# A change to a kernel

A Trainium2 kernel in raw Bass. Each change is traced through the code before it is run; then its result is given, and at the end why.

## The inputs

The reference program's inputs, by name, type and shape:

~~~text
x: float32 [64, 64, 1024]
cond_512: float32 [64, 128]
L0_cond_weights: float32 [4, 64, 64, 3]
L0_cond_biases: float32 [4, 64]
L0_cond_mod_w: float32 [4, 64, 128]
L0_cond_mod_b: float32 [4, 64]
L1_cond_weights: float32 [4, 64, 64, 3]
L1_cond_biases: float32 [4, 64]
L1_cond_mod_w: float32 [4, 64, 128]
L1_cond_mod_b: float32 [4, 64]
L2_cond_weights: float32 [4, 64, 64, 3]
L2_cond_biases: float32 [4, 64]
L2_cond_mod_w: float32 [4, 64, 128]
L2_cond_mod_b: float32 [4, 64]
L3_cond_weights: float32 [4, 64, 64, 3]
L3_cond_biases: float32 [4, 64]
L3_cond_mod_w: float32 [4, 64, 128]
L3_cond_mod_b: float32 [4, 64]
~~~

## The kernel

This version passes the check below. Parts that the changes do not touch are left out, as marked.

~~~python
from contextlib import ExitStack
import numpy as np
import concourse.bass as bass
from concourse import mybir
F32 = mybir.dt.float32
F32R = mybir.dt.float32r
ALU = mybir.AluOpType
ACT = mybir.ActivationFunctionType
IDENT = ACT.Identity
NB, C, L, SD = 64, 64, 1024, 128
NBLK, NLAY, K = 4, 4, 3
NL = NBLK * NLAY
SCALE = 1.0 / float(np.sqrt(C * K ** 2))
EPS = 1e-8
M = L // 2
XW = M + 1
ZPAD = 2
GS = 8
NG = NB // GS
NR = 3
QS = 4
STEPS = [(p % NG, p // NG) for p in range(NG * NBLK)]
NS = len(STEPS)
NN = NS * GS
NQ = NN // QS
V_LEAD, G_LEAD = 7, 4
V_LATE, G_LATE = {2: 1}, {1: 0}
NW = 2
FIRST_EDGES, EDGE_SLOT, EDGE_STEPS = 48, 4, (0, 3, 4, 7)
GATHER, APPLY = 1, 2
PARTS = (slice(2, 3), slice(0, 2), slice(3, 4))
NPART = len(PARTS)
BUILD = {36: 0, 40: 1}
BUILD_FIRST = {28: 0, 32: 1}
SQUARES, STYLE, DEMOD, NEWTON, TABLES, BIAS_U, BIAS_S, SPLIT_W, R_TAP0, R_TAP1, R_TAP2, SPLIT_R, RECIP = range(13)
SETUP_SLOTS = {16: (SQUARES, R_TAP0), 17: (STYLE,), 18: (DEMOD,), 19: (RECIP, R_TAP1), 20: (NEWTON,), 22: (R_TAP2,),
               23: (TABLES,), 24: (SPLIT_W,), 25: (BIAS_U, SPLIT_R), 26: (BIAS_S,)}
FIRST_BIAS = {8: BIAS_U, 10: BIAS_S}
OFF_MW, OFF_W1T, OFF_W2, OFF_WT, OFF_W1N, OFF_W0 = 0, 256, 448, 704, 1280, 1472
PACK = OFF_WT
WALL = OFF_W0 + 4 * C
YT, OT, ST = 0, 8 * C, 17 * C
NSET = 6 * C
SMALL = NB + 2 * NL + 7 * K + 2 * 8 * K
LT = {0: 0, 2: 1, 3: 2}
NJ = 7
ALLBLUR = [1, 6, 15, 20, 15, 6, 1]
ZP, OP, VG, EP = 0, 2, 4, 6
def blur_table():
    t = np.zeros((2 * C, NJ * K), np.float32)
    for half in range(2):
        for j in range(NJ):
            for c in range(K):
                i = 2 * j - 8 - half + 4 + c
                if -6 <= 2 * j - 8 - half <= 2 and 0 <= i < 7:
                    t[half * C:(half + 1) * C, j * K + c] = ALLBLUR[i] / 32.0
    return t
# ... lines 58 to 74 left out
def build(nc, x, ends, pack, taps, w3in, small, sets, out):
    ctx = ExitStack()
    with ctx:
        def sb(name, shape, dt=F32):
            return ctx.enter_context(nc.sbuf_tensor(name, shape, dt))
        def sem(name):
            return ctx.enter_context(nc.semaphore(name))
        ps = ctx.enter_context(nc.psum_tensor("ps", [128, 8, 512], F32))
# ... lines 83 to 97 left out
        tab = {n: sb(f"t_{n}", [128, NBLK, NB]) for n in names}
        Bk = sb("Bk", [128, NBLK + 1, NB])
        X = sb("X", [128, NR * GS, XW])
        xh = [sb(f"xh{i}", [128, XW + 1], F32R) for i in range(3)]
        xl = [sb(f"xl{i}", [128, XW + 1], F32R) for i in range(3)]
        zh = [sb(f"zh{i}", [128, M + 4], F32R) for i in range(2)]
        zl = [sb(f"zl{i}", [128, M + 4], F32R) for i in range(2)]
        w3q = sb("w3q", [128, 2, QS, C])
        w3h = sb("w3h", [128, 2, QS, C], F32R)
# ... lines 107 to 110 left out
        gp = sb("gp", [128, QS, 4, C])
        gh = [sb(f"gh{i}", [128, QS // 2, 8, C], F32R) for i in range(3)]
        gl = [sb(f"gl{i}", [128, QS // 2, 8, C], F32R) for i in range(3)]
        xr = sb("xr", [128, NB, 8])
        xe = sb("xe", [128, NB, 8])
# ... lines 116 to 122 left out
        LC = NLAY * C
        scr = sb("scr", [128, LC * (K + 6) + 2 * NJ * C + 8 * C])
        def xcols(lo, n):
            return scr[:, lo:lo + n]
# ... lines 127 to 130 left out
        bv = xcols(LC * (K + 5), 3 * NB)[0:C].rearrange("p (i b) -> p i b", i=3)
        rf = [xcols(LC * (K + 6) + i * NJ * C, NJ * C).rearrange("p (j c) -> p j c", j=NJ) for i in range(2)]
        etmp = xcols(LC * (K + 6) + 2 * NJ * C, 8 * C).rearrange("p (j c) -> p j c", j=8)
        rp = [rf[1], xcols(LC * (K + 6) + 2 * NJ * C, NJ * C).rearrange("p (j c) -> p j c", j=NJ)]
        styleT = misc[:, 0:NB]
        vec = misc[:, NB:NB + 2 * NL]
        coef = misc[:, NB + 2 * NL:NB + 2 * NL + 7 * K]
        ecoef = misc[:, NB + 2 * NL + 7 * K:SMALL].rearrange("p (i j t) -> p i j t", i=2, t=K)
        mwT = pk[:, :, OFF_MW:OFF_W1T].rearrange("p k (l c) -> p k l c", l=NLAY)
        w1T = pk[:, :, OFF_W1T:OFF_W2].rearrange("p k (t c) -> p k t c", t=K)
        w2f = pk[:, :, OFF_W2:OFF_WT].rearrange("p k (j c) -> p k j c", j=4)
        wT2 = pk[:, :, OFF_WT:OFF_W1N].rearrange("p k (l t c) -> p k l t c", l=3, t=K)
        wT = wT2[0:C]
        w1n = pk[:, :, OFF_W1N:OFF_W0].rearrange("p k (t c) -> p k t c", t=K)
        w0f = pk[:, :, OFF_W0:WALL].rearrange("p k (j c) -> p k j c", j=4)
        yt = pk[:, :, YT:YT + 8 * C].rearrange("p k (j c) -> p k j c", j=8)
        ot = pk[:, :, OT:OT + 8 * C].rearrange("p k (j c) -> p k j c", j=8)
        st_ = pk[:, :, ST:ST + NSET].rearrange("p k (j c) -> p k j c", j=6)
        s = {n: sem(f"s_{n}") for n in [
            "c_small", "w3in",
            "w2hi", "w0hi", "wl", "w2l", "w0l", "rp", "rf", "rhi", "rl", "rt", "S0", "wsq", "w2f", "wa", "w0f", "wb", "w3rest",
            "ws", "Sp", "sq", "Dp", "var", "rcp", "sqrt", "e2", "warm",
            "bv1", "bp1", "bv2", "bp2", "tabs",
            "z0",
            "xhi", "xlo", "conv0", "zhi", "zlo", "convg", "xnew",
            "xb", "oed", "ety", "eto",
            "w3q", "w3h", "w3l", "V", "vf", "vh", "vl", "G", "gp", "gh", "ghs", "glr", "gl",
            "xend", "xr", "xg", "zE", "zv", "ze", "yE", "yv", "ye", "sE", "sv", "se", "oE", "ov", "en",
            "eap",
            "dve_set", "chp"]}
        s_pack = [sem(f"s_pack{k}") for k in range(NBLK)]
        s_taps = [sem(f"s_taps{k}") for k in range(NBLK)]
        s_sets = [sem(f"s_sets{k}") for k in range(NBLK)]
        NP = NR * GS // 2
        s_in = [sem(f"s_in{i}") for i in range(NP)]
        s_out = [sem(f"s_out{i}") for i in range(NP)]
        def where(n):
            st, i = divmod(n, GS)
            g, k = STEPS[st]
            return st, k, g * GS + i, n % (NR * GS)
        def pair_of(n):
            return n // 2 % NP, n // (NR * GS) + 1
        def applied(st):
            return max(0, st - NG + 1)
        def v_at(n):
            if n in V_LATE or n in V_LATE.values():
                return (V_LATE[n] + V_LEAD) // QS if n in V_LATE else None
            q, i = divmod(n + V_LEAD, QS)
            return q if i == 0 and 0 <= q < NQ else None
        def g_at(n):
            if n in G_LATE or n in G_LATE.values():
                return (G_LATE[n] + G_LEAD) // QS if n in G_LATE else None
            q, i = divmod(n + G_LEAD, QS)
            return q if i == 0 and 0 <= q < NQ else None
        def edge_at(n):
            for k in range(NBLK):
                i = n - k * NB - (EDGE_SLOT if k else FIRST_EDGES)
                if i in EDGE_STEPS:
                    return k, EDGE_STEPS.index(i)
            return None, None
        def ends_at(n):
            for k in range(NBLK):
                if n == (k * NB + GATHER if k else FIRST_EDGES - 3):
                    return k
            return None
        def finished_at(n):
            first = (NBLK - 1) * NB
            start = first + EDGE_SLOT + EDGE_STEPS[-1] + 1
            done, at = [], first
            for i in range(start, n + 1):
                done = list(range(at, min(at + 4, i - 1, NN)))
                at += len(done)
            return done
        def loads_at(n):
            last = (NBLK - 1) * NB + NR * GS
            for m in (n + 10, n + 13):
                if m % GS == 0 and NR * GS <= m < NN and (m >= last) == (m == n + 10):
                    return range(m, m + GS, 2)
            return ()
        def setup_at(n):
            k, i = n // NB + 1, n % NB
            return (k, SETUP_SLOTS.get(i, ())) if k < NBLK else (None, ())
        def build_at(n):
            k, i = n // NB, n % NB
            at = [(0, BUILD_FIRST[n])] if n in BUILD_FIRST else []
            return at + ([(k + 1, BUILD[i])] if i in BUILD and k + 1 < NBLK else [])
        def sets_at(n):
            k, i = n // NB, n % NB
            if n == max(BUILD_FIRST) + 1:
                return 0
            return k + 1 if i == max(BUILD) + 1 and k + 1 < NBLK else None
        block = ctx.enter_context(nc.Block())
        @block.sync
        def _(sp):
            def load(n):
                p, use = pair_of(n)
                st, k, b, sl = where(n)
                if use > 1:
                    sp.wait_ge(s_out[p], 32 * (use - 1))
                    if where(n - NR * GS)[1] < NBLK - 1:
                        sp.wait_ge(s["xr"], st - NR + 1)
                if k >= 1:
                    q, made = pair_of(n - NB)
                    sp.wait_ge(s_out[q], 32 * made)
                src = out if k else x
                sp.dma_start(X[:, sl:sl + 2, :], src[b:b + 2].rearrange("b p m -> p b m")).then_inc(s_in[p], 16)
            def store(n):
                p, use = pair_of(n)
                st, k, b, sl = where(n)
                if k < NBLK - 1:
                    sp.wait_ge(s["xnew"], n + 1)
                else:
                    sp.wait_ge(s["oed"], b + 1)
                sp.dma_start(out[b], X[:, sl, :]).then_inc(s_out[p], 16)
            sp.dma_start(misc[:, :], small).then_inc(s["c_small"], 16)
            sp.dma_start(pk[0:C, 0, OFF_WT:OFF_W1N], taps[0, 0:C, 0:OFF_W1N - OFF_WT]).then_inc(s["wa"], 16)
            load(0)
            sp.dma_start(pk[:, 0, OFF_W0:WALL], taps[0, :, OFF_W0 - PACK:]).then_inc(s["w0f"], 16)
            sp.dma_start(pk[C:128, 0, OFF_WT:OFF_W1N], taps[0, C:128, 0:OFF_W1N - OFF_WT]).then_inc(s["wb"], 16)
            sp.dma_start(pk[:, 0, OFF_W1N:OFF_W0], taps[0, :, OFF_W1N - PACK:OFF_W0 - PACK]).then_inc(s["wb"], 16)
            for n in range(2, 2 * GS, 2):
                load(n)
            sp.dma_start(w3f[:, 1:, :, :].rearrange("p k j c -> p (k j c)"), w3in[:, 2 * C:]).then_inc(s["w3rest"], 16)
            for n in range(2 * GS, NR * GS, 2):
                load(n)
            for k in range(1, NBLK):
                sp.dma_start(pk[:, k, 0:PACK], pack[k]).then_inc(s_pack[k], 16)
                sp.dma_start(pk[:, k, PACK:WALL], taps[k]).then_inc(s_taps[k], 16)
                if k == 1:
                    sp.dma_start(xe[:, :, :], ends).then_inc(s["xend"], 16)
            for n in range(NN + 4):
                if n < NN and sets_at(n) is not None:
                    k = sets_at(n)
                    sp.wait_ge(s["eto"], k + 1)
                    sp.dma_start(pk[:, k, ST:ST + NSET], sets[k]).then_inc(s_sets[k], 16)
                if 1 <= n <= (NBLK - 1) * NB:
                    store(n - 1)
                for m in finished_at(n):
                    store(m)
                for m in loads_at(n):
                    load(m)
            for n in range(NN - NR * GS, NN, 2):
                p, use = pair_of(n)
                sp.wait_ge(s_out[p], 32 * use)
        @block.tensor
        def _(pe):
            fl = ps[:, EP:EP + 2, :].rearrange("p k n -> p (k n)")
            def twice(at, n, a, b, first=True, last=True):
                for h in range(2):
                    m = pe.matmul(fl[h * C:(h + 1) * C, at:at + n], a, b, start=first, stop=last, skip_group_check=True)
                return m
            def setup(k, stage):
                if stage == STYLE:
                    pe.wait_ge(s_pack[k], 16)
                    if k >= 1:
                        pe.wait_ge(s["bv2"], k)
                    if k >= 2:
                        pe.wait_ge(s["sv"], k)
                    for l in range(NLAY):
                        m = twice(l * NB, NB, mwT[:, k, l, :], styleT)
                    m.then_inc(s["Sp"], 1)
                elif stage == DEMOD:
                    pe.wait_ge(s["sq"], k + 1)
                    pe.wait_ge(s["ws"], k + 1)
                    if k >= 1:
                        pe.wait_ge(s["tabs"], k)
                    if k >= 2:
                        pe.wait_ge(s["ov"], k)
                    for l in range(NLAY):
                        m = twice(512 + l * NB, NB, wsum[:, 3 if l == 1 else LT[l], :], ssq[:, l, :])
                    m.then_inc(s["Dp"], 1)
                elif stage == BIAS_U:
# ... lines 303 to 318 left out
            setup(0, DEMOD)
            def products(out_ap, ah, al, bh, bl, first, last):
                pe.matmul(out_ap, ah, bh, start=first, stop=False, skip_group_check=True)
                pe.matmul(out_ap, ah, bl, start=False, stop=False, skip_group_check=True)
                return pe.matmul(out_ap, al, bh, start=False, stop=last, skip_group_check=True)
            def stacked(out_ap, ah, al, b, first, last):
                pe.matmul(out_ap, ah, b, start=first, stop=False, skip_group_check=True)
                return pe.matmul(out_ap, al, b, start=False, stop=last, skip_group_check=True)
            def conv0(n):
                k, b = where(n)[1], n % 2
                pe.wait_ge(s["xlo"], n + 1)
                if n % NB == 0:
                    pe.wait_ge(s["w0l"], k + 1)
                if n >= 2:
                    pe.wait_ge(s["zlo"], n - 1)
                for d in range(2):
                    w = slice(2 * d, 2 * d + 2)
                    m = products(ps[:, ZP + b, :], w0h[:, k % NW, w, :], w0l[:, k % NW, w, :],
                                 xh[n % 3][:, d:d + M], xl[n % 3][:, d:d + M], d == 0, d == 1)
                m.then_inc(s["conv0"], 1)
            def convg(n):
                q, i, b = n // QS, n % QS, n % 2
                pe.wait_ge(s["zlo"], n + 1)
                if i % 2 == 0:
                    pe.wait_ge(s["ghs"], 2 * q + 1 + i // 2)
                    pe.wait_ge(s["gl"], 2 * q + 1 + i // 2)
                if n >= 2:
                    pe.wait_ge(s["xnew"], n - 1)
                for j, d in enumerate((1, 0, -1, -2)):
                    c = slice(ZPAD + d, ZPAD + d + M)
                    m = products(ps[:, OP + b, :], gh[n // 2 % 3][:, n % 2, 2 * j:2 * j + 2, :], gl[n // 2 % 3][:, n % 2, 2 * j:2 * j + 2, :],
                                 zh[b][:, c], zl[b][:, c], j == 0, j == 3)
                m.then_inc(s["convg"], 1)
            def v_products(q):
                k = STEPS[q * QS // GS][1]
                pe.wait_ge(s["w3l"], q + 1)
                pe.wait_ge(s["wl"], k + 1)
                pe.wait_ge(s["w2l"], k + 1)
                if q >= 1:
                    pe.wait_ge(s["gp"], q)
                a = ps[:, VG, :].rearrange("p (o s c) -> p o s c", o=2, s=QS)
                b = ps[:, VG + 1, 0:QS * C].rearrange("p (s c) -> p s c", s=QS)
                for o, c, first in ((a[:, 0], slice(0, 2), True), (a[:, 1], slice(2, 4), False)):
                    products(o, w2h[:, k % NW, c, :], w2l[:, k % NW, c, :], w3h[:, 0], w3l[:, :, :], first, False)
                for o, c, first in ((a[:, 1], slice(0, 2), False), (b, slice(2, 4), True)):
                    m = stacked(o, w2d[:, k % NW, c, :], w2dl[:, k % NW, c, :], w3h[:, 1], first, True)
                m.then_inc(s["V"], 1)
            def g_products(q):
                k = STEPS[q * QS // GS][1]
                pe.wait_ge(s["vl"], q + 1)
                pe.wait_ge(s["rt"], k + 1)
                pe.wait_ge(s["rl"], k + 1)
                seen = set()
                for jw in range(NJ - 1):
                    for sg in range(4):
                        for o in range(3):
# ... lines 375 to 379 left out
                            if o < 2 and (jw, sg) != (0, 0):
                                m = products(ps[:, bank, at:at + QS * C],
                                             rh[:, k % NW, jw:jw + 2, :], rl[:, k % NW, jw:jw + 2, :],
                                             vh[:, o, :, :], vl[:, o, :, :], first, False)
                            else:
                                m = stacked(ps[:, bank, at:at + QS * C],
                                            rd[:, k % NW, jw:jw + 2, :], rdl[:, k % NW, jw:jw + 2, :],
                                            vh[:, o + 1, :, :], first, False)
                            seen.add(bank)
                m.then_inc(s["G"], 1)
            def edge(k, stage):
                started = min(NBLK, max(2, k + 1))
                if stage == 0:
                    pe.wait_ge(s["xg"], k + 1)
                    pe.wait_ge(s["bv2"], started)
                    o = ps[:, EP, 0:NB * 6].rearrange("p (s e c) -> p s e c", s=NB, e=2)
                    xv = xe[:, :, :].rearrange("p s (e c) -> p s e c", e=2)
                    for d in range(2):
# ... lines 398 to 458 left out
        def _(act):
# ... lines 460 to 462 left out
            def squares(k):
                act.activation(wsq[:, 0:3], wT[:, k], ACT.Square)
                if k == 0:
                    act.wait_ge(s_pack[0], 16)
                act.activation(wsq[:, 3], w1T[0:C, k], ACT.Square).then_inc(s["wsq"], 1)
            def w2hi(k):
                if k >= NW:
                    act.wait_ge(s["V"], (k - NW + 1) * NB // QS)
                act.activation(w2h[:, k % NW], w2f[:, k], ACT.Copy)
                for h in range(2):
                    ins = act.activation(w2d[h * C:(h + 1) * C, k % NW], w2f[0:C, k], ACT.Copy)
                ins.then_inc(s["w2hi"], 1)
            def w0hi(k):
                if k >= NW:
                    act.wait_ge(s["conv0"], (k - NW + 1) * NB)
                act.activation(w0h[:, k % NW], w0f[:, k], ACT.Copy).then_inc(s["w0hi"], 1)
            def rhi(k):
                act.wait_ge(s["rf"], k + 1)
                if k >= NW:
                    act.wait_ge(s["G"], (k - NW + 1) * NB // QS)
                act.activation(rh[:, k % NW, :, :], rf[0], ACT.Copy)
            def rdouble(k):
                for h in range(2):
                    ins = act.activation(rd[h * C:(h + 1) * C, k % NW], rf[0][0:C], ACT.Copy)
                ins.then_inc(s["rhi"], 1)
            def w2lows():
                act.wait_ge(s["w2l"], 1)
                for h in range(2):
                    ins = act.activation(w2dl[h * C:(h + 1) * C, 0], w2l[0:C, 0].bitcast(F32), ACT.Copy)
                ins.then_inc(s["wl"], 1)
            def rlows():
                act.wait_ge(s["rl"], 1)
                for h in range(2):
                    ins = act.activation(rdl[h * C:(h + 1) * C, 0], rl[0:C, 0].bitcast(F32), ACT.Copy)
                ins.then_inc(s["rt"], 1)
            def root(l, count):
                act.wait_ge(s["rcp"], count)
                act.activation(dall[:, l, :], tmp[:, l, :], ACT.Sqrt).then_inc(s["sqrt"], 1)
            def setup(k, stage):
# ... lines 502 to 510 left out
                elif stage == SPLIT_W:
                    rhi(k)
                    rdouble(k)
            def xhi(n):
                st, k, b, sl = where(n)
                act.wait_ge(s["S0"], k + 1)
                if k == 0:
                    p, use = pair_of(n)
                    act.wait_ge(s_in[p], 16 * use)
                else:
                    act.wait_ge(s["eap"], applied(st))
                if n >= 3:
                    act.wait_ge(s["conv0"], n - 2)
                act.activation(xh[n % 3][:, 0:XW], X[:, sl, :], ACT.Copy, scale=tab["S0"][:, k, b:b + 1]) \
                    .then_inc(s["xhi"], 1)
            def zhi(n):
                st, k, b, sl = where(n)
                act.wait_ge(s["conv0"], n + 1)
                act.wait_ge(s["bv2" if k else "bv1"], k + 1)
                if n >= 2:
                    act.wait_ge(s["convg"], n - 1)
                act.activation(zh[n % 2][:, ZPAD:ZPAD + M], ps[:, ZP + n % 2, :], IDENT,
                               bias=tab["bx"][:, k, b:b + 1]).then_inc(s["zhi"], 1)
            def xb(n):
                st, k, b, sl = where(n)
                act.wait_ge(s["xlo"], n + 1)
                act.activation(X[:, sl, :], X[:, sl, :], IDENT, bias=Bk[:, NBLK, b:b + 1]).then_inc(s["xb"], 1)
            def w3hi(q):
                act.wait_ge(s["w3q"], q + 1)
                if q >= 1:
                    act.wait_ge(s["V"], q)
                act.activation(w3h[:, :, :, :], w3q[:, :, :, :], ACT.Copy).then_inc(s["w3h"], 1)
            def vhi(q):
                act.wait_ge(s["vf"], q + 1)
                if q >= 1:
                    act.wait_ge(s["G"], q)
                act.activation(vh[:, 0:2, :, :], vf[:, 0:2, :, :], ACT.Copy)
                act.activation(vh[0:C, 2:4, :, :], vf[0:C, 1:3, :, :], ACT.Copy).then_inc(s["vh"], 1)
            def ghi(h):
                act.wait_ge(s["gp"], h // 2 + 1)
                if h >= 3:
                    act.wait_ge(s["convg"], 2 * (h - 2))
                src, dst = gp[:, 2 * (h % 2):2 * (h % 2) + 2, :, :], gh[h % 3]
                act.activation(dst[:, :, 0:8:2, :], src, ACT.Copy).then_inc(s["gh"], 1)
                act.activation(dst[C:128, :, 1:8:2, :], src[0:C], ACT.Copy)
                act.activation(dst[0:C, :, 1:6:2, :], src[C:128, :, 1:4, :], ACT.Copy).then_inc(s["ghs"], 1)
# ... lines 557 to 601 left out
        def _(dve):
            chain = [0]
            def link(ins):
                chain[0] += 1
                ins.then_inc(s["dve_set"], 1)
                dve.wait_ge(s["dve_set"], chain[0])
            def bc(a, n):
                return a.unsqueeze(2).broadcast_to([a.shape[0], a.shape[1], n])
            fl = ps[:, EP:EP + 2, :].rearrange("p k n -> p (k n)")
            def recip(l, count):
                dve.wait_ge(s["var"], max(1, count - NPART + 1))
                dve.reciprocal(tmp[:, l, :], var[:, l, :]).then_inc(s["rcp"], 1)
            def styles(k):
                dve.tensor_copy(tab["S0"][:, k, :], sall[:, 0, :]).then_inc(s["S0"], 1)
            def newton(l, count):
                dve.wait_ge(s["sqrt"], count)
                a, b, c = tmp[:, l, :], dall[:, l, :], var[:, l, :]
                link(dve.scalar_tensor_tensor(a, b, -0.5 * SCALE, b, ALU.mult, ALU.mult))
                link(dve.tensor_tensor(a, a, c, ALU.mult))
                link(dve.scalar_tensor_tensor(b, a, 1.5 * SCALE, b, ALU.add, ALU.mult))
            def setup(k, stage):
                T = {n: t[:, k, :] for n, t in tab.items()}
                mb, bi = vec[:, 4 * k:4 * k + 4], [vec[:, NL + 4 * k + l:NL + 4 * k + l + 1] for l in range(NLAY)]
                def ch(a):
                    return a.broadcast_to([128, NB])
                if stage == SQUARES:
                    dve.wait_ge(s["wsq"], k + 1)
                    link(dve.tensor_tensor(wsum, wsq[:, :, 0, :], wsq[:, :, 1, :], ALU.add))
                    dve.tensor_tensor(wsum, wsum, wsq[:, :, 2, :], ALU.add).then_inc(s["ws"], 1)
                elif stage == STYLE:
                    dve.wait_ge(s["Sp"], k + 1)
# ... lines 633 to 636 left out
                elif stage == DEMOD:
                    dve.wait_ge(s["Dp"], k + 1)
                    dve.tensor_scalar(var, fl[:, 512:512 + 4 * NB].rearrange("p (l b) -> p l b", l=NLAY),
                                      SCALE * SCALE, EPS, ALU.mult, ALU.add).then_inc(s["var"], 1)
                elif stage == RECIP:
                    recip(slice(0, NLAY), k + NPART)
# ... lines 643 to 652 left out
                    dve.tensor_copy(T["D3"], dall[:, 3, :])
# ... lines 654 to 660 left out
                elif stage in (R_TAP0, R_TAP1, R_TAP2):
# ... lines 662 to 665 left out
                    if t == 1:
                        link(dve.tensor_tensor(rf[0], rf[0], rf[1], ALU.add))
                    elif t == 2:
                        dve.tensor_tensor(rf[0], rf[0], rf[1], ALU.add).then_inc(s["rf"], 1)
                elif stage == SPLIT_W:
                    dve.wait_ge(s["w2hi"], k + 1)
# ... lines 672 to 674 left out
                    for h in range(2):
                        ins = dve.tensor_tensor(w2dl[h * C:(h + 1) * C, k % NW], w2f[0:C, k], w2h[0:C, k % NW].bitcast(F32), ALU.subtract)
                    ins.then_inc(s["wl"], 1)
                elif stage == SPLIT_R:
                    dve.wait_ge(s["rhi"], k + 1)
                    dve.tensor_tensor(rl[:, k % NW, :, :], rf[0], rh[:, k % NW, :, :].bitcast(F32), ALU.subtract).then_inc(s["rl"], 1)
                    for h in range(2):
                        ins = dve.tensor_tensor(rdl[h * C:(h + 1) * C, k % NW], rf[0][0:C],
                                                rh[0:C, k % NW].bitcast(F32), ALU.subtract)
                    ins.then_inc(s["rt"], 1)
                elif stage == BIAS_U:
                    dve.wait_ge(s["bp1"], k + 1)
                    if k >= 1:
                        dve.tensor_tensor(T["bx"], fl[:, NB:2 * NB], T["bz"], ALU.add)
                    link(dve.tensor_tensor(bv[:, 1, :], fl[0:C, 0:NB], T["E2"][0:C], ALU.mult))
                    dve.tensor_tensor(bv[:, 1, :], bv[:, 1, :], T["sbb"][0:C], ALU.add).then_inc(s["bv2"], 1)
                elif stage == BIAS_S:
                    dve.wait_ge(s["bp2"], k + 1)
                    link(dve.tensor_tensor(T["c3"], fl[:, 512:512 + NB], T["D3"], ALU.mult))
                    link(dve.tensor_tensor(beta, T["c3"], ch(bi[3]), ALU.add))
                    link(dve.tensor_scalar(T["c3"], T["c3"], -1.0, None, ALU.mult))
                    dve.tensor_tensor(Bk[:, k + 1, :], Bk[:, k, :], beta, ALU.add).then_inc(s["tabs"], 1)
            link(dve.memset(Bk[:, 0, :], 0.0))
            dve.wait_ge(s["c_small"], 16)
            dve.wait_ge(s_pack[0], 16)
            def xlo(n):
                st, k, b, sl = where(n)
                dve.wait_ge(s["xhi"], n + 1)
                dve.scalar_tensor_tensor(xl[n % 3][:, 0:XW], X[:, sl, :], tab["S0"][:, k, b:b + 1],
                                         xh[n % 3][:, 0:XW].bitcast(F32), ALU.mult, ALU.subtract).then_inc(s["xlo"], 1)
            def zlo(n):
                st, k, b, sl = where(n)
                dve.wait_ge(s["zhi"], n + 1)
                dve.scalar_tensor_tensor(zl[n % 2][:, ZPAD:ZPAD + M], ps[:, ZP + n % 2, :], tab["bx"][:, k, b:b + 1],
                                         zh[n % 2][:, ZPAD:ZPAD + M].bitcast(F32), ALU.add, ALU.subtract) \
                    .then_inc(s["zlo"], 1)
            def xnew(n):
                st, k, b, sl = where(n)
                dve.wait_ge(s["convg"], n + 1)
                if k == NBLK - 1:
                    dve.wait_ge(s["xb"], b + 1)
                dve.scalar_tensor_tensor(X[:, sl, 1:M], ps[:, OP + n % 2, 1:M], tab["D3"][:, k, b:b + 1], X[:, sl, 1:M],
                                         ALU.mult, ALU.add).then_inc(s["xnew"], 1)
            def vfull(q):
                st, k, b, sl = where(q * QS)
                dve.wait_ge(s["V"], q + 1)
                if q >= 1:
                    dve.wait_ge(s["vl"], q)
                e = tab["E1"][:, k, b:b + QS].unsqueeze(1).unsqueeze(3).broadcast_to([128, 3, QS, C])
                pv = ps[:, VG:VG + 2, :].rearrange("p k (o s c) -> p (k o) s c", s=QS, c=C)[:, 0:3]
                dve.tensor_tensor(vf[:, :, :, :], pv, e, ALU.mult).then_inc(s["vf"], 1)
            def vlo(q):
                dve.wait_ge(s["vh"], q + 1)
                hi = vh[:, :, :, :].bitcast(F32)
                dve.tensor_tensor(vh[C:128, 2:4], vf[0:C, 1:3], hi[0:C, 2:4], ALU.subtract)
                dve.tensor_tensor(vl[:, :, :, :], vf[:, 0:2], hi[:, 0:2], ALU.subtract).then_inc(s["vl"], 1)
            def gscale(q):
                st, k, b, sl = where(q * QS)
                dve.wait_ge(s["G"], q + 1)
                if q >= 1:
                    dve.wait_ge(s["ghs"], 2 * q)
                pg = ps[:, VG:VG + 2, :].rearrange("p k (o s c) -> p s (k o) c", s=QS, c=C)
                t1 = tab["T1"][:, k, b:b + QS].unsqueeze(2).unsqueeze(3).broadcast_to([128, QS, 4, C])
                dve.tensor_tensor(gp[:, :, :, :], pg, t1, ALU.mult).then_inc(s["gp"], 1)
            def glo(h):
                dve.wait_ge(s["gh"], h + 1)
                dst = gl[h % 3]
                dve.tensor_tensor(dst[:, :, 0:8:2, :], gp[:, 2 * (h % 2):2 * (h % 2) + 2, :, :],
                                  gh[h % 3][:, :, 0:8:2, :].bitcast(F32), ALU.subtract).then_inc(s["glr"], 1)
                dve.wait_ge(s["glr"], h + 1)
                dve.tensor_copy(dst[C:128, :, 1:8:2, :], dst[0:C, :, 0:8:2, :].bitcast(F32))
                dve.tensor_copy(dst[0:C, :, 1:6:2, :], dst[C:128, :, 2:8:2, :].bitcast(F32)).then_inc(s["gl"], 1)
            def edge(k, stage):
                def t(name, *shape):
                    a = tab[name][:, k, :]
                    for _ in shape:
                        a = a.unsqueeze(len(a.shape))
                    return a.broadcast_to([128, NB, *shape])
                if stage == 0:
                    dve.wait_ge(s["zE"], k + 1)
                    dve.tensor_tensor(ze[:, :, 1:7], ps[:, EP, 0:NB * 6].rearrange("p (s c) -> p s c", s=NB),
                                      t("bz", 6), ALU.add).then_inc(s["zv"], 1)
                elif stage == 1:
                    dve.wait_ge(s["yE"], k + 1)
                    dve.tensor_tensor(ye[:, :, 1:9].rearrange("p s (q a) -> p s q a", a=2),
                                      ps[:, EP + 1, 0:NB * 8].rearrange("p (a s q) -> p s q a", a=2, s=NB),
                                      t("E1", 4, 2), ALU.mult).then_inc(s["yv"], 1)
                elif stage == 2:
                    dve.wait_ge(s["sE"], k + 1)
                    dve.tensor_tensor(se[:, :, 1:7], ps[:, EP, 0:NB * 6].rearrange("p (s c) -> p s c", s=NB),
                                      t("E2", 6), ALU.mult).then_inc(s["sv"], 1)
                else:
                    dve.wait_ge(s["oE"], k + 1)
                    dve.tensor_tensor(oe[:, :, :], ps[:, EP + 1, 0:NB * 2].rearrange("p (s e) -> p s e", s=NB),
                                      t("D3", 2), ALU.mult).then_inc(s["ov"], 1)
            def w3first():
                dve.wait_ge(s["e2"], 1)
                dve.wait_ge(s["w3in"], 16)
                e = tab["E2"][:, 0, 0:QS].unsqueeze(1).unsqueeze(3).broadcast_to([128, 2, QS, C])
                w = w3f[:, 0, :, :].unsqueeze(2).broadcast_to([128, 2, QS, C])
                dve.tensor_tensor(w3q[:, :, :, :], w, e, ALU.mult).then_inc(s["w3q"], 1)
            def w3first_low():
                dve.wait_ge(s["w3h"], 1)
                hi = w3h[:, :, :, :].bitcast(F32)
                dve.tensor_tensor(w3h[C:128, 1], w3q[C:128, 1], hi[C:128, 1], ALU.subtract)
                dve.tensor_tensor(w3l[:, :, :], w3q[:, 0], hi[:, 0], ALU.subtract).then_inc(s["w3l"], 1)
            def rsum_first(i):
                dve.wait_ge(s["rp"], i + 1)
                ins = dve.tensor_tensor(rf[0], rf[0], rp[i], ALU.add)
                if i == 0:
                    link(ins)
                else:
                    ins.then_inc(s["rf"], 1)
            setup(0, R_TAP0)
            setup(0, STYLE)
# ... lines 790 to 795 left out
            newton(PARTS[0], 1)
            dve.tensor_tensor(tab["E2"][:, 0, :], sall[:, 3, :], dall[:, 2, :], ALU.mult).then_inc(s["e2"], 1)
            w3first()
            link(dve.tensor_tensor(tab["E1"][:, 0, :], sall[:, 2, :], sall[:, 1, :], ALU.mult))
            w3first_low()
            recip(PARTS[1], 2)
            xlo(0)
            recip(PARTS[2], 2)
            vfull(0)
            xlo(1)
            vlo(0)
            newton(PARTS[1], 2)
# ... lines 808 to 810 left out
            dve.wait_ge(s["z0"], 1)
            zlo(0)
            glo(0)
            xlo(2)
            vfull(1)
            zlo(1)
            vlo(1)
            glo(1)
            for n in range(NN):
                if n + 3 < NN:
                    xlo(n + 3)
                if n >= 1:
                    xnew(n - 1)
                if 2 <= n + 1 < NN:
                    zlo(n + 1)
                if n >= 1 and v_at(n - 1) is not None:
                    vlo(v_at(n - 1))
                if edge_at(n)[0] is not None:
                    edge(*edge_at(n))
                k, stages = setup_at(n)
                for stage in stages:
                    setup(k, stage)
                if n in FIRST_BIAS:
                    setup(0, FIRST_BIAS[n])
                for half in range(2):
                    if n - 1 - half >= 0 and g_at(n - 1 - half) is not None:
                        glo(2 * g_at(n - 1 - half) + half)
                if v_at(n) is not None:
                    vfull(v_at(n))
                if g_at(n) is not None:
                    gscale(g_at(n))
            xnew(NN - 1)
        @block.gpsimd
        def _(pool):
            counts, open_ = {"w3q": 1, "w3l": 1}, {}
            def sig(ins, name="chp", by=1):
                ins.then_inc(s[name], by)
                counts[name] = open_[name] = counts.get(name, 0) + by
            def fence():
                for name, n in open_.items():
                    pool.wait_ge(s[name], n)
                open_.clear()
            def link(ins):
                sig(ins)
                fence()
            def pads(a, cols):
                link(pool.memset(a[:, cols].bitcast(F32), 0.0))
            sig(pool.memset(uq[:, 0:GS], 0.0), "warm")
            for a in (zh[0], zh[1], zl[0], zl[1]):
                for cols in (slice(0, ZPAD), slice(ZPAD + M, ZPAD + M + 2)):
                    pads(a, cols)
            pool.wait_ge(s["c_small"], 16)
            pool.wait_ge(s_pack[0], 16)
            for t in (1, 2):
                w = w1T[:, 0, t, :].unsqueeze(1).broadcast_to([128, NJ, C])
                c = coef.rearrange("p (j t) -> p j t", t=K)[:, :, t].unsqueeze(2).broadcast_to([128, NJ, C])
                sig(pool.tensor_tensor(rp[t - 1], w, c, ALU.mult), "rp")
            pool.wait_ge(s["w2hi"], 1)
            sig(pool.tensor_tensor(w2l[:, 0], w2f[:, 0], w2h[:, 0].bitcast(F32), ALU.subtract), "w2l")
            for a in gh + gl:
                link(pool.memset(a[0:C, :, 7, :].bitcast(F32), 0.0))
            sig(pool.memset(se[:, :, :], 0.0), "z0")
# ... lines 873 to 876 left out
            def w3s(q):
                st, k, b, sl = where(q * QS)
                pool.wait_ge(s["e2"], k + 1)
                if k >= 1:
                    pool.wait_ge(s["w3rest"], 16)
                pool.wait_ge(s["V"], q)
                e = tab["E2"][:, k, b:b + QS].unsqueeze(1).unsqueeze(3).broadcast_to([128, 2, QS, C])
                w = w3f[:, k, :, :].unsqueeze(2).broadcast_to([128, 2, QS, C])
                sig(pool.tensor_tensor(w3q[:, :, :, :], w, e, ALU.mult), "w3q")
            def w3lo(q):
                pool.wait_ge(s["w3h"], q + 1)
                fence()
                hi = w3h[:, :, :, :].bitcast(F32)
                link(pool.tensor_tensor(w3h[C:128, 1], w3q[C:128, 1], hi[C:128, 1], ALU.subtract))
                sig(pool.tensor_tensor(w3l[:, :, :], w3q[:, 0], hi[:, 0], ALU.subtract), "w3l")
# ... lines 892 to 909 left out
            def per_sample(name, k, cols):
                return tab[name][:, k, :].unsqueeze(2).broadcast_to([128, NB, cols])
            def gather(st):
                g, k = STEPS[st]
                pool.wait_ge(s["xnew"], GS * (st + 1))
                xv = X[:, st % NR * GS:(st % NR + 1) * GS, :]
                sig(pool.tensor_copy(xr[:, g * GS:(g + 1) * GS, 0:4], xv[:, :, 0:4]))
                sig(pool.tensor_copy(xr[:, g * GS:(g + 1) * GS, 4:8], xv[:, :, M - 3:M + 1]), "xr")
                fence()
            def ends_ready(k):
                raw = xr if k else xe
                pool.wait_ge(s["tabs"], k + 1)
                if k == 0:
                    pool.wait_ge(s["xend"], 16)
                    for a in (ze, ye):
                        sig(pool.memset(a[:, :, :], 0.0))
                else:
                    pool.wait_ge(s["zE"], k)
                    sig(pool.tensor_copy(xr[0:C, :, 1:8:6], en[0:C, (k - 1) % 2]))
                    sig(pool.tensor_copy(xr[C:128, :, 0:8:6], en[C:128, (k - 1) % 2]))
                fence()
                link(pool.tensor_scalar(uq[:, :], tab["ub"][:, k, :], -0.125, None, ALU.mult))
                sig(pool.tensor_tensor(xo[0:C], raw[0:C, :, 1:8:6], per_sample("c3", k, 2)[0:C], ALU.add))
                sig(pool.tensor_tensor(xo[C:128], raw[C:128, :, 0:8:6], per_sample("c3", k, 2)[C:128], ALU.add))
                fence()
                if k:
                    link(pool.tensor_tensor(xe[:, :, :], xr[:, :, :], Bk[:, k, :].unsqueeze(2).broadcast_to([128, NB, 8]), ALU.add))
                    link(pool.memset(xe[0:C, :, 0], 0.0))
                    link(pool.memset(xe[C:128, :, 7], 0.0))
                if k == NBLK - 1:
                    link(pool.tensor_tensor(xo[:, :, :], xo[:, :, :], Bk[:, NBLK, :].unsqueeze(2).broadcast_to([128, NB, 2]),
                                            ALU.add))
                sig(pool.tensor_tensor(xe[:, :, :], xe[:, :, :], per_sample("S0", k, 8), ALU.mult), "xg")
                fence()
            def edge_z(k):
                pool.wait_ge(s["zv"], k + 1)
                zf = ze[:, :, 1:7]
                sig(pool.tensor_tensor(zf, zf, per_sample("T1", k, 6), ALU.mult), "ze")
            def edge_y(k):
                pool.wait_ge(s["yv"], k + 1)
                yf = ye[:, :, 1:9]
                link(pool.tensor_tensor(yf, yf, per_sample("ub", k, 8), ALU.add))
                sig(pool.tensor_tensor(ye[0:C, :, 1], ye[0:C, :, 1], uq[0:C], ALU.add))
                sig(pool.tensor_tensor(ye[C:128, :, 8], ye[C:128, :, 8], uq[C:128], ALU.add), "ye")
                fence()
            def edge_s(k):
                pool.wait_ge(s["sv"], k + 1)
                sf = se[:, :, 1:7]
                sig(pool.tensor_tensor(sf, sf, per_sample("sbb", k, 6), ALU.add), "se")
            def edge_o(k):
                pool.wait_ge(s["ov"], k + 1)
                fence()
                sig(pool.tensor_tensor(en[:, k % 2], oe[:, :, :], xo[:, :, :], ALU.add), "en")
                fence()
            def edge_apply(st):
                g, k = STEPS[st]
                b = g * GS
                for i in range(0, GS, 2):
                    p, use = pair_of(st * GS + i)
                    pool.wait_ge(s_in[p], 16 * use)
                xv, ev = X[:, st % NR * GS:(st % NR + 1) * GS, :], en[:, (k - 1) % 2, b:b + GS, :]
                fence()
                link(pool.tensor_copy(xv[C:128, :, 0:M:M - 1], ev[C:128]))
                link(pool.tensor_scalar(xv[C:128, :, M], Bk[C:128, k, b:b + GS], -1.0, None, ALU.mult))
                sig(pool.tensor_copy(xv[0:C, :, 1:M + 1:M - 1], ev[0:C]))
                sig(pool.tensor_scalar(xv[0:C, :, 0], Bk[0:C, k, b:b + GS], -1.0, None, ALU.mult), "eap")
                fence()
            def finish(n):
                st, k, b, sl = where(n)
                pool.wait_ge(s["xnew"], n + 1)
                ev = en[:, k % 2, b, :]
                fence()
                sig(pool.tensor_copy(X[C:128, sl, 0:M:M - 1], ev[C:128]))
                sig(pool.tensor_copy(X[0:C, sl, 1:M + 1:M - 1], ev[0:C]), "oed")
                fence()
            w3s(1)
            w3lo(1)
            for n in range(NN):
                st, i = divmod(n, GS)
                for m in finished_at(n):
                    finish(m)
                if i == GATHER and st >= 1 and STEPS[st - 1][1] < NBLK - 1:
                    gather(st - 1)
                if ends_at(n) is not None:
                    ends_ready(ends_at(n))
                if i == APPLY and st + 1 < NS and STEPS[st + 1][1] >= 1:
                    edge_apply(st + 1)
                k, stage = edge_at(n)
                if k is not None:
                    (edge_z, edge_y, edge_s, edge_o)[stage](k)
                if v_at(n + 1) is not None:
                    w3lo(v_at(n + 1))
                if v_at(n + 2) is not None:
                    w3s(v_at(n + 2))
                for k, i in build_at(n):
                    build(k, i)
            for n in range(NN, NN + 4):
                for m in finished_at(n):
                    finish(m)
def kernel(**inputs):
# ... lines 1010 to 1013 left out
    def dram(name, a):
        a = np.ascontiguousarray(a)
        arrays[name] = a
        return nc.dram_tensor(name, a.shape, mybir.dt.from_np(a.dtype), kind="ExternalInput").ap()
    x = np.asarray(inputs["x"])
    xin = np.zeros((NB, 128, XW), np.float32)
    xin[:, 0:C, 1:] = x[:, :, 1::2]
    xin[:, C:128, 0:M] = x[:, :, 0::2]
# ... lines 1022 to 1059 left out
    out = nc.dram_tensor("out_x", (NB, 128, XW), F32, kind="ExternalOutput").ap()
# ... lines 1061 to 1069 left out
~~~

## The check

Each version is built for the chip and then run in the instruction-level simulator with its race detector on. The run must end, and the outputs must be finite and agree with the reference within bounds. A version can fail by a data race, a semaphore race, a deadlock, NaN or inf, wrong values, a read of memory that it has not written, or a refusal by the build. The simulator fills memory that was never written with NaN and refuses most reads of bytes that still belong to an earlier tile.

## Change 1, to the kernel above

~~~diff
--- before.py
+++ after.py
@@ -152,7 +152,7 @@
             "ws", "Sp", "sq", "Dp", "var", "rcp", "sqrt", "e2", "warm",
             "bv1", "bp1", "bv2", "bp2", "tabs",
             "z0",
-            "xhi", "xlo", "conv0", "zhi", "zlo", "convg", "xnew",
+            "xhi", "xlo", "conv0", "zhi", "zlo", "convg", "cglast", "xnew", "xlast", "olast",
             "xb", "oed", "ety", "eto",
             "w3q", "w3h", "w3l", "V", "vf", "vh", "vl", "G", "gp", "gh", "ghs", "glr", "gl",
             "xend", "xr", "xg", "zE", "zv", "ze", "yE", "yv", "ye", "sE", "sv", "se", "oE", "ov", "en",
@@ -241,7 +241,13 @@
                     sp.wait_ge(s["xnew"], n + 1)
                 else:
                     sp.wait_ge(s["oed"], b + 1)
-                sp.dma_start(out[b], X[:, sl, :]).then_inc(s_out[p], 16)
+                if n == NN - 1:
+                    sp.wait_ge(s["xlast"], 1)
+                    sp.dma_start(out[b, :, 0:M // 2], X[:, sl, 0:M // 2]).then_inc(s["olast"], 16)
+                    sp.wait_ge(s["xlast"], 2)
+                    sp.dma_start(out[b, :, M // 2:XW], X[:, sl, M // 2:XW]).then_inc(s_out[p], 16)
+                else:
+                    sp.dma_start(out[b], X[:, sl, :]).then_inc(s_out[p], 16)
             sp.dma_start(misc[:, :], small).then_inc(s["c_small"], 16)
             sp.dma_start(pk[0:C, 0, OFF_WT:OFF_W1N], taps[0, 0:C, 0:OFF_W1N - OFF_WT]).then_inc(s["wa"], 16)
             load(0)
@@ -272,6 +278,7 @@
             for n in range(NN - NR * GS, NN, 2):
                 p, use = pair_of(n)
                 sp.wait_ge(s_out[p], 32 * use)
+            sp.wait_ge(s["olast"], 16)
         @block.tensor
         def _(pe):
             fl = ps[:, EP:EP + 2, :].rearrange("p k n -> p (k n)")
@@ -344,6 +351,14 @@
                     pe.wait_ge(s["gl"], 2 * q + 1 + i // 2)
                 if n >= 2:
                     pe.wait_ge(s["xnew"], n - 1)
+                if n == NN - 1:
+                    for part, name in ((0, "cglast"), (M // 2, "convg")):
+                        for j, d in enumerate((1, 0, -1, -2)):
+                            c = slice(ZPAD + d + part, ZPAD + d + part + M // 2)
+                            m = products(ps[:, OP + b, part:part + M // 2], gh[n // 2 % 3][:, n % 2, 2 * j:2 * j + 2, :],
+                                         gl[n // 2 % 3][:, n % 2, 2 * j:2 * j + 2, :], zh[b][:, c], zl[b][:, c], j == 0, j == 3)
+                        m.then_inc(s[name], 1)
+                    return
                 for j, d in enumerate((1, 0, -1, -2)):
                     c = slice(ZPAD + d, ZPAD + d + M)
                     m = products(ps[:, OP + b, :], gh[n // 2 % 3][:, n % 2, 2 * j:2 * j + 2, :], gl[n // 2 % 3][:, n % 2, 2 * j:2 * j + 2, :],
@@ -715,6 +730,18 @@
                     dve.wait_ge(s["xb"], b + 1)
                 dve.scalar_tensor_tensor(X[:, sl, 1:M], ps[:, OP + n % 2, 1:M], tab["D3"][:, k, b:b + 1], X[:, sl, 1:M],
                                          ALU.mult, ALU.add).then_inc(s["xnew"], 1)
+            def xlast():
+                n = NN - 1
+                st, k, b, sl = where(n)
+                dve.wait_ge(s["xb"], b + 1)
+                for part, name in ((0, "cglast"), (1, "convg")):
+                    dve.wait_ge(s[name], 1 if part == 0 else n + 1)
+                    wide = slice(M // 2, M - 1) if part else slice(2, M // 2)
+                    rows, edge = (slice(0, C), slice(M - 1, M)) if part else (slice(C, 128), slice(1, 2))
+                    for r, c in ((slice(0, 128), wide), (rows, edge)):
+                        ins = dve.scalar_tensor_tensor(X[r, sl, c], ps[r, OP + n % 2, c], tab["D3"][r, k, b:b + 1], X[r, sl, c],
+                                                       ALU.mult, ALU.add)
+                    ins.then_inc(s["xlast"], 1)
             def vfull(q):
                 st, k, b, sl = where(q * QS)
                 dve.wait_ge(s["V"], q + 1)
@@ -839,7 +866,7 @@
                     vfull(v_at(n))
                 if g_at(n) is not None:
                     gscale(g_at(n))
-            xnew(NN - 1)
+            xlast()
         @block.gpsimd
         def _(pool):
             counts, open_ = {"w3q": 1, "w3l": 1}, {}
@@ -976,7 +1003,10 @@
                 fence()
             def finish(n):
                 st, k, b, sl = where(n)
-                pool.wait_ge(s["xnew"], n + 1)
+                if n < NN - 1:
+                    pool.wait_ge(s["xnew"], n + 1)
+                else:
+                    pool.wait_ge(s["xb"], b + 1)
                 ev = en[:, k % 2, b, :]
                 fence()
                 sig(pool.tensor_copy(X[C:128, sl, 0:M:M - 1], ev[C:128]))
~~~

### Trace

1. The hunks in order.
 - Semaphores: `cglast`, `xlast` and `olast` are added.
 - `store`: for `n == NN - 1`, one DMA of `X[:, sl, :]` becomes two. Columns 0:256 go out after `xlast` 1 and increment `olast`. Columns 256:513 go out after `xlast` 2 and increment `s_out[p]`.
 - Sync tail: a wait for `olast` 16.
 - `convg`: for `n == NN - 1`, two groups of matmuls write column halves of `ps[:, OP + b, :]`, incrementing `cglast`, then `convg`.
 - DVE: a new `xlast()` with four `scalar_tensor_tensor` instructions, reading `ps[:, OP + n % 2, ...]` and updating `X`.
 - DVE tail: `xnew(NN - 1)` becomes `xlast()`.
 - Pool `finish`: the last sample waits on `xb`, not `xnew`.

2. Numbers. `NG` is 8, `NS` 32 and `NN` 256, so the last n is 255. `divmod(255, 8)` gives st 31, i 7. `STEPS[31]` is (7, 3), so k is 3, b is 63 and sl is 255 % 24 = 15. `M` is 512, `M // 2` 256, `XW` 513. In `convg`, q is 63 and the local b is 255 % 2 = 1; with `OP` 2, the output lies in PSUM bank 3. One bank is 512 fp32 columns, so both halves share bank 3.

3. Store counts. `pair_of(255)` gives p = 127 % 12 = 7 and use = 255 // 24 + 1 = 11. Is the final `sp.wait_ge(s_out[p], 32 * use)`, 352, still reachable? Sample 255 adds 16 to `s_out[7]` through its second DMA, just as before; the first DMA has its own `olast`, waited for at 16. The counts agree.

4. Does anything still need `xnew` at 256? The DVE now increments it for n = 0 to 254, ending at 255. `store(255)` takes the `oed` branch because k is 3. `finish(255)` takes its new `xb` branch. `convg(255)` needs 254. `gather` runs only for steps with k below 3. No printed wait needs 256, so the removed increment strands nobody.

5. Can `finish(255)` race with `xlast`, now that it no longer waits for the DVE? Pool writes rows 64:128 at columns 0 and 511, and rows 0:64 at columns 1 and 512. The DVE writes, and reads through `in1`, these places: all rows at 2 to 255, rows 64:128 at 1, all rows at 256 to 510, rows 0:64 at 511. The two sets are disjoint. Together the DVE pieces cover what `xnew` wrote, less the elements that Pool replaces.

6. Is Pool behind the full-row write in ACT's `xb(255)`? `pool.wait_ge(s["xb"], b + 1)` asks for 64, and `xb` is incremented once per sample of the last block, so its 64th increment belongs to b = 63. `xlast` waits for the same value. `xb(n)` itself waits for `xlo` n+1, so earlier readers of the raw row are done. The values in `en` are fenced in `edge_o`. This access closes.

7. Does the first store half see all its bytes? Columns 2:256 and the upper part of column 1 come from the two part-0 DVE instructions; `xlast` is incremented on the second. The first has no increment, but the Trainium skill's PSUM page calls the VectorE queue strict FIFO, and the pair write disjoint elements with no read-after-write between them. Pool's columns 0 and 1 come before `oed` 64. The second DMA similarly waits for `xlast` 2. Rows 0:64 at column 0 and rows 64:128 at column 512 are left by `xb`, before both.

8. Operand legality. The narrow instructions use r = 64:128 or 0:64 on output, PSUM input, SBUF input and scalar alike, so every operand starts at the same partition. There is one PSUM tensor input. The one-column slices keep two dimensions. On PE, the moving slices are `ZPAD + d + part`: the least start is 2 - 2 = 0 and the greatest end is 2 + 1 + 256 + 256 = 515, within the 516 columns of `zh`. All are legal.

9. Does the second group's `start=True` spoil the first half? The first half's four products have all been issued when it comes. By the Trainium skill's PSUM page, `first_mm` clears bits over the whole bank, not data, and the first half receives no further matmul. The second half's first product overwrites and the rest add. The sums stay right.

10. Who touches bank 3 between `cglast` and the last `convg`? The PE loop is `for part, name in ((0, "cglast"), (M // 2, "convg"))`. After the first part, `m.then_inc(s["cglast"], 1)` fires on completion of that half's last matmul. PE then goes straight on with `ps[:, OP + b, 256:512]`; no wait stands between the parts. The second part consists of 4 `products` calls of 3 matmuls, 12 instructions, each writing 128 partitions of bank 3.

11. On the DVE, `dve.wait_ge(s[name], 1 ...)` for `cglast` releases `xlast` part 0. Its wide instruction reads `ps[:, 3, 2:256]` on 128 partitions, and the narrow one reads `ps[64:128, 3, 1:2]`. Nothing makes these reads wait for `convg` 256, nor makes PE's second group wait for `xlast` 1. Is there an indirect order? PE's waits for n = 255 (`zlo`, `xnew` 254 and, on even i only, `ghs` and `gl`) all stand before the first part. The DVE's `xb` wait concerns ACT and does not depend on the last convolution. So no edge orders PE's writes against the DVE's reads.

12. Do disjoint columns rescue it? The skill's PSUM page says that two engines on one bank and 32-partition quadrant collide whatever the addresses; it measured TensorE writes against VectorE reads, with disjoint columns included, as `PSUM_COLLISION` with wrong data read. Here every quadrant is shared. Outside this change the printed bank uses are serialised: `zlo` follows `zhi` on one bank, and `convg(n)` waits for `xnew` n-1 before reusing its bank. The halves are kept apart by address only, which that page rejects: it asks for a guard by bank.

13. Remaining place: the edge reads in part 1 wait for `convg` 256, when PE has finished with bank 3, so part 1 is clean. Line ranges left out on ACT and PE could not add an order inside `convg` or `xlast`, both printed whole in the diff.

14. Weighing. The store split, Pool's earlier edge writes, the counters and the accumulation flags hold. The fault is the overlap of DVE part-0 reads with PE's second-half writes in bank 3. It is unordered on any schedule, and splitting the last sample this way invites exactly that overlap. The forecast is a PSUM bank conflict, reported as a data race; the residual doubt is whether the detector judges by bank or by byte.

Verdict before the run: it fails with a data race (chance of passing: 13 in 100).

### Result

The version failed with a data race.

~~~text
PsumBankConflict: PSUM bank conflict (core 0): DVE READ(ps) and the earlier PE WRITE(ps) both use PSUM bank 3, partitions 0-31, and nothing orders them: the earlier instruction is PE instruction #6902 and engine DVE is only synchronized with PE instructions through #6890.
Prior Instruction I-9736 :  PE Matmult out=[dt.float32@ps_set+1792:[[4096, 128], [1, 256]]] in=[dt.float32r@zh1_set+256:[[516, 128], [1, 256]], dt.float32r@gl1_set+896:[[1024, 128], [1, 128]]] start_tensor_calc=False stop_tensor_calc=True tile_size=(128, 128) tile_position=(0, 0)  update:S[s_convg]++1
Current Instruction I-16200 : DVE TensorScalarPtr wait:S[s_cglast]>=1 out=[dt.float32@X_set+7697:[[12312, 128], [1, 254]]] in=[dt.float32@ps_set+1538:[[4096, 128], [1, 254]], dt.float32@t_D3_set+255:[[256, 128], [1, 1]], dt.float32@X_set+7697:[[12312, 128], [1, 254]]] op0=AluOpType.mult reverse0=False op1=AluOpType.add reverse1=False apply_transpose=False is_tensor_scalar_addr=False is_scalar_tensor_tensor=True is_tensor_tensor_scan=False negate_second_output=False 
~~~

## Trying a fix

Steps 10 to 12 found it: the message's PE Matmult I-9736, at `ps` offset 1792, is column 256 of bank 3, while DVE I-16200 reads 254 columns from 1538 after only `cglast`. The halves need different banks; bank `ZP + b` is free after `zlo` 256.

~~~diff
--- before.py
+++ after.py
@@ -356,5 +356,5 @@
                         for j, d in enumerate((1, 0, -1, -2)):
                             c = slice(ZPAD + d + part, ZPAD + d + part + M // 2)
-                            m = products(ps[:, OP + b, part:part + M // 2], gh[n // 2 % 3][:, n % 2, 2 * j:2 * j + 2, :],
+                            m = products(ps[:, (ZP if part else OP) + b, part:part + M // 2], gh[n // 2 % 3][:, n % 2, 2 * j:2 * j + 2, :],
                                          gl[n // 2 % 3][:, n % 2, 2 * j:2 * j + 2, :], zh[b][:, c], zl[b][:, c], j == 0, j == 3)
                         m.then_inc(s[name], 1)
@@ -740,5 +740,5 @@
                     rows, edge = (slice(0, C), slice(M - 1, M)) if part else (slice(C, 128), slice(1, 2))
                     for r, c in ((slice(0, 128), wide), (rows, edge)):
-                        ins = dve.scalar_tensor_tensor(X[r, sl, c], ps[r, OP + n % 2, c], tab["D3"][r, k, b:b + 1], X[r, sl, c],
+                        ins = dve.scalar_tensor_tensor(X[r, sl, c], ps[r, (ZP if part else OP) + n % 2, c], tab["D3"][r, k, b:b + 1], X[r, sl, c],
                                                        ALU.mult, ALU.add)
                     ins.then_inc(s["xlast"], 1)
~~~

The second group now writes bank 1 while DVE part 0 reads bank 3. PE's wait for `zlo` 256 puts both `zlo(255)` and, through it, `zhi(255)` before that write, and no `conv0` follows. Part 1 reads bank 1 after `convg` 256. No counts or space change. The remaining risk is a second fault in the unordered Pool and DVE writes to neighbouring columns of `X`, or a left-out use of bank 1; both look unlikely. Chance of passing: 88 in 100.

The patched version passed the check.

The pass confirms that the shared bank was the fault and that reusing `ZP + b` left none that the check sees; it was not run on a chip. The patch cures the race and keeps the overlap, with no wait added. Two words of the cause are too strong: "only `cglast`" leaves out `xlast`'s wait for `xb` 64, an order against ACT and not against PE's second group, and "need different banks" ignores that a wait for `convg` 256 would also do, giving up the overlap.

## Why change 1 failed

Engines are kept apart in PSUM by bank and 32-partition quadrant, not by address; the Trainium skill's PSUM page gives the rule. Before the change one `xnew` waited for `convg` n+1, which the sample's last matmul increments, so no matmul of that sample was left when the DVE read. On a chip the failing version would be open to error 1004 and to wrong data whenever the two accesses overlap in time.

The trace in hindsight. The forecast of a failure was right, and steps 10 to 12 decided it: the 12 matmuls counted in step 10 are the distance from PE #6890 to #6902.

One remark in step 13 is wrong: `convg` is not "printed whole in the diff", whose hunk begins at its `gl` wait. It is whole only together with the kernel listing, whose further waits, for `zlo` and `ghs`, stand before the first part.

Step 14's doubt whether the detector judges "by bank or by byte" is settled: by bank. Step 6 rested partly on left-out ACT lines, where the `xb` calls stand; the patched version's pass is consistent with it, as it is with the disjoint Pool and DVE writes of step 5.

To carry over. When a PSUM result is split so that one half is read while TensorE writes the other, check that the halves lie in different banks or different quadrants, or that a semaphore orders the read against every remaining matmul on that bank and quadrant.
